# A change to a kernel

A Trainium2 kernel in raw Bass. Each change is traced through the code before it is run; then its result is given, and at the end why.

## The inputs

The reference program's inputs, by name, type and shape:

~~~text
L0_attn_x: float32 [2, 1024, 128]
L0_attn_Wq: float32 [6, 128, 128]
L0_attn_bq: float32 [6, 128]
L0_attn_Wk: float32 [6, 128, 128]
L0_attn_bk: float32 [6, 128]
L0_attn_Wv: float32 [6, 128, 128]
L0_attn_bv: float32 [6, 128]
L0_attn_Wo: float32 [6, 128, 128]
L0_attn_bo: float32 [6, 128]
L0_attn_W1: float32 [6, 128, 512]
L0_attn_b1: float32 [6, 512]
L0_attn_W2: float32 [6, 512, 128]
L0_attn_b2: float32 [6, 128]
L0_attn_ln1_g: float32 [6, 128]
L0_attn_ln1_b: float32 [6, 128]
L0_attn_ln2_g: float32 [6, 128]
L0_attn_ln2_b: float32 [6, 128]
L0_attn_lnf_g: float32 [128]
L0_attn_lnf_b: float32 [128]
L0_ffn_kernel: float32 [128, 128]
L0_ffn_bias: float32 [128]
L0_ffn_a: float32 [128, 16]
L0_ffn_b: float32 [16, 128]
~~~

## The kernel

This version passes the check below. Parts that the changes do not touch are left out, as marked.

~~~python
from contextlib import ExitStack
from itertools import groupby
import concourse.bass as bass
from concourse import mybir
F32 = mybir.dt.float32
F16 = mybir.dt.float16
BF16 = mybir.dt.bfloat16
ALU = mybir.AluOpType
ACT = mybir.ActivationFunctionType
AX_X = mybir.AxisListType.X
P = 128
L, B, T, D, HID, NH = 6, 2, 1024, 128, 512, 16
HD = D // NH
SETS = 4
AHEAD = 8
BUFS = 6
G = 32
BANK = 512
TILES = B * T // P
TB = T // P
HC = HID // P
KROWS = 101
MSCALE = 256.0
SCALE = float(HD) ** -0.5
EPS = 1e-5
def popcount(f):
    return bin(f).count("1")
def plan_chunks():
    pieces = [(0, 0, BANK), (0, BANK, BANK)]
    for f in sorted(range(1, G), key=popcount):
        pieces.append((f, 0, 32 << (5 - popcount(f))))
    plan, at = [], 0
    for f, q0, n in pieces:
        plan.append((at // BANK, at % BANK, f, q0, n))
        at += n
    return plan
PLAN = plan_chunks()
CHUNKS = PLAN[-1][0] + 1
NMAX = len(PLAN) - 2
def in_chunk(c):
    return [x[1:] for x in PLAN if x[0] == c]
def max_steps(stream, n):
    return sum(len(in_chunk(c)) for u, c in [x for x in stream if x[1] >= 2][:n])
def queries(ap, f, bits):
    runs = []
    for free, run in groupby([not (f >> i) & 1 for i in range(bits - 1, -1, -1)] + [True] * 5):
        runs.append((free, len(list(run))))
    names = "abcdefgh"[:len(runs)]
    v = ap.rearrange(f"p ({' '.join(names)}) -> p {' '.join(names)}",
                     **{k: 1 << n for k, (_, n) in zip(names, runs)})
    return v[(slice(None),) + tuple(slice(None) if free else 0 for free, _ in runs)]
def packed(ap, f, bits):
    runs = [len(list(run)) for free, run in
            groupby([not (f >> i) & 1 for i in range(bits - 1, -1, -1)] + [True] * 5) if free]
    names = "abcdefgh"[:len(runs)]
    return ap.rearrange(f"p ({' '.join(names)}) -> p {' '.join(names)}",
                        **{k: 1 << n for k, n in zip(names, runs)})
LAG = 2
EVAC = 4
FLOW = [(s, c) for s in range(SETS) for c in range(CHUNKS)]
MLP_AT = FLOW.index((1, 8))
FLOW[MLP_AT:MLP_AT] = [("f1", i) for i in range(2 * HC)]
END_AT = len(FLOW)
FLOW += [("end", i) for i in range(CHUNKS + AHEAD + 2)]
AT_INVERSE, AT_RATIO, AT_BIAS, AT_OUTPUT, AT_STATS_1 = (0, 5), (0, 11), (0, 12), (0, 13), (0, 14)
AT_NORM_1, AT_TURN_1 = (1, 3), (1, 5)
AT_MLP_2, AT_STATS_2, AT_NORM_2, AT_TURN_2 = (1, 8), (1, 15), (2, 3), (2, 5)
AT_PROJECT, AT_EM, AT_MASKED = (2, 8), (2, 14), (3, 0)
START_0 = (3, 0)
AT_BITS = [(0, 2), (0, 3), (0, 4), (0, 5), (0, 8), (0, 12), (1, 1), (1, 9), (1, 11), (1, 14), (2, 0)]
AT_CLIP, AT_WEIGH_C, AT_COUNT, AT_ADD_DEN, AT_ADD_NUM = (3, 3), (3, 5), (3, 7), (3, 11), (3, 14)
POOL_LO = {(0, 7), (0, 11), (1, 0), (1, 8), (1, 10), (1, 13), (2, 1), (2, 8), (2, 11), (2, 14), (3, 1), (3, 9), (3, 13)}
VALUES_AT = 2
TURN_LAG = 2
ROW_LAG, EXTRA_LAG = 1, 3
def at(place):
    return FLOW.index(place)
def first_passes(cur, tail, nxt):
    places = {}
    if cur:
        free = [i for i in range(END_AT) if tail or FLOW[i][0] != "f1"]
        chunks = [(1, c) for c in range(AHEAD, CHUNKS)] + [(u, c) for u in (2, 3) for c in range(CHUNKS)]
        places.update(zip(chunks, free))
    if nxt:
        start = at(START_0) if cur else END_AT
        for c in range(CHUNKS):
            places[0, c] = start + c
        for c in range(AHEAD):
            places[1, c] = max(start + CHUNKS, END_AT + VALUES_AT) + c
    return places
def products():
    places = {}
    for s in range(SETS):
        for c in range(CHUNKS):
            i = at((s, c)) + LAG
            if s:
                i = max(i, places[s - 1, CHUNKS - 1] + EVAC + c // 2)
            if places:
                i = max(i, last)
            places[s, c] = last = i
    return places
def value_moves(i):
    j = 2 * (i - END_AT - VALUES_AT)
    return (j, j + 1) if 0 <= j < CHUNKS else ()
def work_uses(cur, tail, nxt):
    uses = [[] for _ in FLOW]
    first = first_passes(cur, tail, nxt)
    if tail:
        for i in range(TB):
            uses[at(AT_OUTPUT) + i // 4].append(("o", i))
            uses[at(AT_MLP_2) + i].append(("f2", i))
        for g in range(2):
            uses[at(AT_TURN_1) + g].append(("t1", g))
            uses[at(AT_TURN_2) + g].append(("t2", g))
    for u in ([1, 2, 3] if cur else []) + ([0] if nxt else []):
        uses[first[u, CHUNKS - 1] + TURN_LAG].append(("turn", u))
        uses[first[u, CHUNKS - 1] + TURN_LAG + EXTRA_LAG].append(("e", u))
    for g in range(2):
        if cur:
            uses[at(AT_EM) + g].append(("em", g))
            uses[at(AT_MASKED) + g].append(("c", g))
        if nxt:
            uses[at(AT_PROJECT) + g].append(("q", g))
            uses[at(AT_PROJECT) + 2 + g].append(("k", g))
    return uses
def spread_places(first):
    places = {u: first[u, 0] - 4 for u in (2, 3) if (u, 0) in first}
    if (0, 0) in first:
        places[0] = first[0, 0] - 1
        places[1] = first[0, 0] + 4
    return places
def by_pool(s, c):
    return (s, c) in POOL_LO
def lo_count(s, c, pool):
    return sum(by_pool(i, j) == pool for i in range(s + 1) for j in range(CHUNKS) if (i, j) <= (s, c))
def work_order(cur, tail, nxt):
    order = []
    for place in work_uses(cur, tail, nxt):
        for kind, i in place:
            if kind not in ("o", "f2"):
                order.append((kind, i))
            elif i % 4 == 0:
                order.append((kind, i // 4))
    return order
def build(nc, x, wq, wk, wv, wo, w1, w2, acols, tcols, rows, lnf, fw, fbias, fa, fb,
          ident, masks, kextra, qextra, qrows, pos, nmask, out):
    with ExitStack() as ctx:
        def sb(name, shape, dt=F32):
            return ctx.enter_context(nc.sbuf_tensor(name, shape, dt))
        def psum(name, shape):
            return ctx.enter_context(nc.psum_tensor(name, shape, F32))
        def sem(name):
            return ctx.enter_context(nc.semaphore(name))
        s1 = psum("s1", [P, 2, BANK])
        s2 = psum("s2", [P, 2, BANK])
        sums = psum("sums", [P, T])
        work = psum("work", [P, 2, BANK])
        h = sb("h", [P, TILES, D])
        x1 = sb("x1", [P, TILES, D])
        xn = sb("xn", [P, TB, D])
        ht = sb("ht", [P, B * T])
        ysub = sb("ysub", [P, T])
        ylast = sb("ylast", [P, 1])
        csum = sb("csum", [P, T])
        q_hl = sb("q_hl", [P, 2, T], F16)
        k_hl = sb("k_hl", [P, 2, T], F16)
        qs = sb("qs", [P, SETS, T], F16)
        kst = sb("kst", [P, 2, T], F16)
        ks = sb("ks", [P, SETS, G, SETS, 32], F16)
        vb = sb("vb", [P, SETS, G, 96], BF16)
        sc = sb("sc", [P, 3, BANK], BF16)
        mrun = sb("mrun", [P, 2, T], BF16)
        mt = sb("mt", [P, 32])
        mx = sb("mx", [P, TB, 32], F16)
        mxe = sb("mxe", [P, TB, SETS, 4, HD], F16)
        probs = sb("probs", [P, BUFS, BANK])
        plo = sb("plo", [P, BUFS, BANK], BF16)
# ... lines 178 to 229 left out
        S = {n: sem(n) for n in names}
# ... lines 231 to 238 left out
        class Work:
            def __init__(self, cur, tail, nxt):
                self.order = work_order(cur is not None, tail is not None, nxt is not None)
            def bank(self, key):
                return work[:, self.order.index(key) % 2, :]
            def claim(self, eng, key):
                i = self.order.index(key)
                if i >= 2:
                    eng.wait_ge(work_free[i % 2], i // 2)
            def filled(self, eng, key):
                eng.wait_ge(work_full, self.order.index(key) + 1)
            def free(self, key):
                return work_free[self.order.index(key) % 2]
            def freed(self, eng, key):
                i = self.order.index(key)
                eng.wait_ge(work_free[i % 2], i // 2 + 1)
        def phases(eng, run):
            def end(n):
                eng.sem_inc(phase_in, 1)
                eng.wait_ge(phase_out, n)
                eng.sem_inc(phase_begun, 1)
# ... lines 260 to 272 left out
        def first_units(cur, nxt):
            return ([1, 2, 3] if cur is not None else []) + ([0] if nxt is not None else [])
        def stacks(cur, nxt):
            return ([2, 3] if cur is not None else []) + ([0, 1] if nxt is not None else [])
        def passes_at(cur, tb, nxt):
            places = {i: [] for i in range(len(FLOW))}
            stream = first_passes(cur is not None, tb is not None, nxt is not None)
            for x, i in stream.items():
                places[i].append(x)
            return places, list(stream)
        weigh_places = products()
        weigh_at = {i: [x for x, j in weigh_places.items() if j == i] for i in range(len(FLOW))}
        NPRE = {}
        pre_steps = (["amax", "amax_t", "amax_all", "amax_b", "scale", "q_div", "q_round", "q_clip",
# ... lines 287 to 305 left out
        def after(eng, step):
            eng.wait_ge(pre, NPRE[step])
        def prev(eng, step):
            if NPRE[step] > 1:
                eng.wait_ge(pre, NPRE[step] - 1)
        def value_block(j):
            a, i = divmod(j, 4)
            src = s2[32 * a:32 * a + 32, :, :].rearrange("p g (t s i d) -> p (g t) s i d", t=4, s=SETS, i=4)
            def place(part):
                c = 32 * part + HD * i
                return vb[32 * i:32 * i + 32, :, :, c:c + HD].rearrange("p s (t a) d -> p t a s d", a=4)[:, :, a, :, :]
            return src[:, :, :, i, :], place
        block = ctx.enter_context(nc.Block())
        @block.sync
# ... lines 320 to 331 left out
            def attn_weights(b, l):
                one = bass.ds(l, 1)
                for i, src in enumerate((wq, wk, wv)):
                    sp.dma_start(qkv_sb[:, b, i, :], src[one, :, :].rearrange("a p n -> (a p) n")).then_inc(attn_w[b], 16)
                sp.dma_start(acols_sb[:, b, :], acols[one, :, :].rearrange("a p n -> (a p) n")).then_inc(attn_w[b], 16)
            def tail_weights(l):
                one = bass.ds(l, 1)
                for dst, src in ((tcols_sb[:], tcols), (wo_sb[:], wo), (w1_sb[:], w1)):
                    sp.dma_start(dst, src[one, :, :].rearrange("a p n -> (a p) n")).then_inc(tail_w, 16)
                sp.dma_start(rows_sb[:].rearrange("p r d -> p (r d)"),
                             rows[one, :].rearrange("a n -> (a n)").partition_broadcast(P)).then_inc(tail_w, 16)
                sp.dma_start(w2_sb[:], w2[one, :, :].rearrange("a (c p) n -> p (a c) n", p=P)).then_inc(tail_w, 16)
            def restack(u, b):
                r = slice(32 * u, 32 * u + 32)
                for i, part in enumerate((0, 1, 0)):
                    sp.dma_start(kst[32 * i:32 * i + 32, u % 2, :], k_hl[r, part, :]).then_inc(k_in[u], 16)
                for i, part in enumerate((0, 0, 1)):
                    sp.dma_start(qs[32 * i:32 * i + 32, u, :], q_hl[r, part, :]).then_inc(q_in[u], 16)
# ... lines 350 to 370 left out
            def clear(n):
                sp.wait_ge(phase_in, 4 * n)
                sp.sem_inc(cleared, 1)
                sp.sem_clear(range(S[names[0]].num, S[names[-1]].num + 1))
                sp.sem_inc(phase_out, 1)
# ... lines 376 to 394 left out
        def _(pe):
            def transposes(b, g, dst):
                for i in range(4):
                    last = pe.transpose(dst[:, i * P:(i + 1) * P], xn[:, 4 * g + i, :], ident_sb[:])
                return last
            pe.wait_ge(consts_in, 16 * 14)
            after(pe, "amax")
# ... lines 402 to 408 left out
            def half_ffn(which, b):
                for g in range(2):
                    prev(pe, f"{which}{b}_t{g}")
                    transposes(b, g, work[:, g, :]).then_inc(pre, 1)
                for g in range(2):
                    prev(pe, f"{which}{b}_f{g}")
                    for i in range(4):
                        mm = pe.matmul(work[:, g, i * P:(i + 1) * P],
                                       ht[:, (b * TB + 4 * g + i) * P:][:, 0:P], weff[:],
                                       start=True, stop=True)
                    mm.then_inc(pre, 1)
# ... lines 420 to 424 left out
            def run(cur, tb, nxt, nl):
                W = Work(cur, tb, nxt)
# ... lines 427 to 430 left out
                def project(i, kind, g):
                    if i == 0 and g == 0:
                        pe.wait_ge(attn_w[nxt], 64 * nl + 64)
                        if tb is not None:
                            pe.wait_ge(ht_ready, 4)
                    W.claim(pe, (kind, g))
                    pe.matmul(W.bank((kind, g)), qkv_sb[:, nxt, i, :], ht[:, nxt * T + g * BANK:][:, 0:BANK],
                              start=True, stop=True).then_inc(work_full, 1)
                def values():
                    if cur is not None:
                        pe.wait_ge(p_ready, SETS * CHUNKS)
                    for t in range(TB):
                        mm = pe.matmul(s2[:, t // 4, (t % 4) * P:(t % 4 + 1) * P], ht[:, nxt * T + t * P:][:, 0:P],
                                       qkv_sb[:, nxt, 2, :], start=True, stop=True)
                    mm.then_inc(v_ready, 1)
                def scores(u, c, dst, nrows, ready):
                    for at, f, q0, n in in_chunk(c):
                        q = qs[0:nrows, u, :]
                        rhs = q[:, q0:q0 + n] if f == 0 else queries(q, f, 5)
                        o = dst[:, at:at + n] if f == 0 else packed(dst[:, at:at + n], f, 5)
                        mm = pe.matmul(o, ks[0:nrows, u, f, :, :].rearrange("p s j -> p (s j)"), rhs,
                                       start=True, stop=True)
                    mm.then_inc(ready, 1)
                def first_pass(u, c):
                    n = stream.index((u, c))
                    if c == 0:
                        pe.wait_ge(q_in[u], 48)
                        pe.wait_ge(stack_ready, stack.index(u) + 1)
                    if n >= 2:
                        pe.wait_ge(s1_free, n - 1)
                    scores(u, c, s1[:, c % 2, :], KROWS, s1_ready)
                def second_pass(u, c):
                    n = u * CHUNKS + c
                    if c == 0 and u:
                        pe.wait_ge(ext_done, u)
                    if n >= 2:
                        pe.wait_ge(p_ready, n - 1)
                    scores(u, c, s2[:, c % 2, :], P, s2_ready)
                def weigh(u, c):
                    n = u * CHUNKS + c
                    if c == 0 and u:
                        pe.wait_ge(pv_evac, 2 * u)
                        pe.wait_ge(num_sum, u)
                    pe.wait_ge(p_ready, n + 1)
                    pe.wait_ge(lo_pool if by_pool(u, c) else lo_dve, lo_count(u, c, by_pool(u, c)))
                    high = probs[:, n % BUFS, :].bitcast(BF16).rearrange("p (n two) -> p n two", two=2)[:, :, 1]
                    for k, weights in enumerate((high, plo[:, n % BUFS, :])):
                        for at, f, q0, cnt in in_chunk(c):
                            pr = weights[:, at:at + cnt]
                            lhs = vb[:, u, f, :]
                            if f == 0:
                                mm = pe.matmul(sums[0:96, q0:q0 + cnt], lhs, pr, start=(k == 0), stop=(k == 1),
                                               skip_group_check=True)
                                continue
                            halves = 1 if f & 16 else 2
                            for g in range(halves):
                                part = pr[:, g * (cnt // halves):(g + 1) * (cnt // halves)]
# ... lines 488 to 491 left out
                def turn_max(u):
                    W.claim(pe, ("turn", u))
                    k = [x for x in stream if x[1] >= 2].index((u, CHUNKS - 1))
                    pe.wait_ge(max_step, max_steps(stream, k + 1))
                    o = W.bank(("turn", u)).bitcast(BF16)
                    for t in range(TB):
                        mm = pe.transpose(o[:, t * P:(t + 1) * P], mrun[:, u % 2, t * P:(t + 1) * P], ident_b[:])
                    mm.then_inc(work_full, 1)
                def extras(u):
                    pe.wait_ge(mx_ready, first.index(u) + 1)
                    W.claim(pe, ("e", u))
                    o = W.bank(("e", u))
                    for t in range(TB):
                        r = slice(96, P) if t < 4 else slice(64, 96)
                        mm = pe.matmul(o[r, (t % 4) * P:(t % 4 + 1) * P], mx[:, t, :], ident_h[:],
                                       start=True, stop=True)
                    mm.then_inc(work_full, 1)
                def max_rows(g):
                    W.claim(pe, ("em", g))
                    for i in range(4):
                        t = 4 * g + i
                        mm = pe.matmul(W.bank(("em", g))[:, i * P:(i + 1) * P],
                                       mxe[:, t, :, :, :].rearrange("p s h d -> p (s h d)"), ident_h[:],
                                       start=True, stop=True)
                    mm.then_inc(work_full, 1)
                def masked_sums(g):
                    pe.wait_ge(y_ready, 1)
                    W.claim(pe, ("c", g))
                    pe.matmul(W.bank(("c", g)), qkv_sb[:, cur, 2, :], ysub[:, g * BANK:(g + 1) * BANK],
                              start=True, stop=True).then_inc(work_full, 1)
                def output(t):
                    g, i = divmod(t, 4)
                    if t == 0:
                        pe.wait_ge(att_ready, 1)
                    if i == 0:
                        W.claim(pe, ("o", g))
                    mm = pe.matmul(W.bank(("o", g))[:, i * P:(i + 1) * P], num[:, tb, t * P:(t + 1) * P], wo_sb[:],
                                   start=True, stop=True)
                    if i == 3:
                        mm.then_inc(work_full, 1)
                def turn(k, g):
                    pe.wait_ge(xn_ready, k)
                    W.claim(pe, (f"t{k}", g))
                    transposes(tb, g, W.bank((f"t{k}", g))).then_inc(work_full, 1)
                def mlp_1(i):
                    g, c = divmod(i, HC)
                    if i < 2 and cur is not None:
                        pe.wait_ge(p_ready, MLP_AT)
                    if i >= 2:
                        pe.wait_ge(hid_ready, i - 1)
                    pe.wait_ge(ht_ready, g + 1)
                    pe.matmul(s2[:, i % 2, :], w1_sb[:, c * P:(c + 1) * P],
                              ht[:, tb * T + g * BANK:][:, 0:BANK], start=True, stop=True).then_inc(f1_ready, 1)
                def mlp_2(t):
                    g, i = divmod(t, 4)
                    pe.wait_ge(hid_ready, HC * (g + 1))
                    if i == 0:
                        W.claim(pe, ("f2", g))
                    for c in range(HC):
                        mm = pe.matmul(W.bank(("f2", g))[:, i * P:(i + 1) * P], hid[:, c, t * P:(t + 1) * P],
                                       w2_sb[:, c, :], start=(c == 0), stop=(c == HC - 1))
                    if i == 3:
                        mm.then_inc(work_full, 1)
                for i, place in enumerate(FLOW):
                    if cur is not None and place[0] in range(SETS):
                        if tb is not None and i == MLP_AT + 2 * HC:
                            pe.wait_ge(hid_ready, 2 * HC)
# ... lines 559 to 566 left out
                    for use, k in uses[i]:
# ... lines 568 to 585 left out
                        if use == "k":
                            project(1, "k", k)
                    if nxt is not None and i == END_AT:
                        values()
            after(pe, "consts")
# ... lines 591 to 594 left out
        def _(act):
            def run(cur, tb, nxt, nl):
                W = Work(cur, tb, nxt)
                first = first_units(cur, nxt)
                lasts = first_passes(cur is not None, tb is not None, nxt is not None)
                e_at = {u: lasts[u, CHUNKS - 1] + TURN_LAG + EXTRA_LAG for u in first}
                def cast_hi(i, kind, dst, g):
                    if i == 0 and g == 0:
                        act.wait_ge(attn_w[nxt], 64 * nl + 64)
                    W.filled(act, (kind, g))
                    act.activation(dst[:, 0, g * BANK:(g + 1) * BANK], W.bank((kind, g)), ACT.Identity,
                                   bias=acols_sb[:, nxt, i:i + 1], scale=1.0).then_inc(hi_cast, 1)
                def copy_scores(u, c):
                    used = sum(x[-1] for x in in_chunk(c))
                    act.wait_ge(s1_ready, stream.index((u, c)) + 1)
                    if c < 2:
                        dst = mrun[:, u % 2, c * BANK:(c + 1) * BANK]
                    else:
                        k = [x for x in stream if x[1] >= 2].index((u, c))
                        if k >= 3:
                            act.wait_ge(max_step, max_steps(stream, k - 2))
                        dst = sc[:, k % 3, 0:used]
                    act.copy(dst, s1[:, c % 2, 0:used]).then_inc(s1_free, 1)
                def exp_scores(u, c):
                    n = u * CHUNKS + c
                    if n >= BUFS:
                        act.wait_ge(pv_done, n - BUFS + 1)
                    act.wait_ge(s2_ready, n + 1)
                    used = sum(x[-1] for x in in_chunk(c))
                    act.activation(probs[:, n % BUFS, 0:used], s2[:, c % 2, 0:used], ACT.Exp,
                                   scale=SCALE).then_inc(p_ready, 1)
                def take_sums(u):
                    act.wait_ge(pv_done, (u + 1) * CHUNKS)
                    r = slice(32 * u, 32 * u + 32)
                    act.copy(den[r, cur, :], sums[64:96, :]).then_inc(pv_evac, 1)
                    act.copy(num[r, cur, :], sums[32:64, :]).then_inc(pv_evac, 1)
                def extras(u):
                    W.filled(act, ("e", u))
                    n = first.index(u)
                    act.copy(qs[96:P, u, 0:BANK], W.bank(("e", u))[96:P, :])
                    act.copy(qs[96:P, u, BANK:T], W.bank(("e", u))[64:96, :]).then_inc(ext_done, 1)
                    act.wait_ge(ext_done, n + 1)
                    act.sem_inc(W.free(("e", u)), 1)
                def turned(k, g):
                    key = (f"t{k}", g)
                    W.filled(act, key)
                    act.activation(ht[:, tb * T + g * BANK:][:, 0:BANK], W.bank(key), ACT.Identity,
                                   bias=tcols_sb[:, 2 * k + 4:2 * k + 5],
                                   scale=tcols_sb[:, 2 * k + 3:2 * k + 4]).then_inc(ht_ready, 1)
                    act.wait_ge(ht_ready, 2 * k - 1 + g)
                    act.sem_inc(W.free(key), 1)
                def norm(k):
                    act.wait_ge(rstd_ready, k + 1)
                    for t in range(TB):
                        ins = act.activation(xn[:, t, :], h[:, tb * TB + t, :], ACT.Identity,
                                             bias=minus_mean[:, t:t + 1], scale=rstd[:, t:t + 1])
                    ins.then_inc(xn_ready, 1)
                def value_bias():
                    act.wait_ge(ratio_ready, 1)
                    act.activation(num[:, tb, :], num[:, tb, :], ACT.Identity, bias=bv_col,
                                   scale=1.0).then_inc(att_ready, 1)
                def gelu(i):
                    g, c = divmod(i, HC)
                    act.wait_ge(f1_ready, i + 1)
                    act.activation(hid[:, c, g * BANK:(g + 1) * BANK], s2[:, i % 2, :], ACT.Gelu,
                                   bias=tcols_sb[:, 1 + c:2 + c], scale=1.0).then_inc(hid_ready, 1)
                def masked_weights(g):
                    W.filled(act, ("em", g))
                    act.activation(em[:, g * BANK:(g + 1) * BANK], W.bank(("em", g)), ACT.Exp,
                                   scale=SCALE * MSCALE).then_inc(W.free(("em", g)), 1)
                def masked_sums(g):
                    W.filled(act, ("c", g))
                    act.copy(csum[:, g * BANK:(g + 1) * BANK], W.bank(("c", g))).then_inc(W.free(("c", g)), 1)
                def place_values(j):
                    if j == 0:
                        act.wait_ge(v_ready, 1)
                        if cur is not None:
                            act.wait_ge(pv_done, SETS * CHUNKS)
                    src, place = value_block(j)
                    act.copy(place(0), src).then_inc(vb_hi, 1)
                passes, stream = passes_at(cur, tb, nxt)
                for i, place in enumerate(FLOW):
                    if cur is not None and place[0] in range(SETS):
                        exp_scores(*place)
                    if tb is not None and place[0] == "f1":
                        gelu(place[1])
                    for u, c in passes[i]:
                        copy_scores(u, c)
                    if cur is not None:
                        for u in range(SETS):
                            if i == weigh_places[u, CHUNKS - 1] + (1 if u < SETS - 1 else VALUES_AT + 6):
                                take_sums(u)
                        if i - at(AT_EM) in (0, 1):
                            masked_weights(i - at(AT_EM))
                        if i - at(AT_MASKED) in (0, 1):
                            masked_sums(i - at(AT_MASKED))
                    for u in first:
                        if i == e_at[u] + 1:
                            extras(u)
                    if tb is not None:
                        if place == AT_BIAS:
                            value_bias()
                        if place == AT_NORM_1:
                            norm(0)
                        if place == AT_NORM_2:
                            norm(1)
                        if i - at(AT_TURN_1) in (0, 1):
                            turned(1, i - at(AT_TURN_1))
                        if i - at(AT_TURN_2) in (0, 1):
                            turned(2, i - at(AT_TURN_2))
                    if nxt is not None:
                        if i - at(AT_PROJECT) in (0, 1):
                            cast_hi(0, "q", q_hl, i - at(AT_PROJECT))
                        if i - at(AT_PROJECT) in (2, 3):
                            cast_hi(1, "k", k_hl, i - at(AT_PROJECT) - 2)
                        for j in value_moves(i):
                            place_values(j)
                if cur is not None:
                    act.wait_ge(pv_evac, 2 * SETS)
                    for g in range(2):
                        W.freed(act, ("c", g))
            after(act, "consts")
            phases(act, run)
        @block.gpsimd
        def _(pool):
            steps = [0]
            def done(ins):
                steps[0] += 1
                ins.then_inc(pool_step, 1)
                pool.wait_ge(pool_step, steps[0])
            pool.memset(mhalf[:], -0.5)
            def rsqrt(out_sem):
                done(pool.tensor_scalar(rstd[:], mv[:, :, 1], EPS, None, ALU.add))
                pool.tensor_tensor(rstd[:], rstd[:], mhalf[:], ALU.pow).then_inc(out_sem, 1)
            def outer_rsqrt(name):
                prev(pool, f"{name}_rstd")
                rsqrt(pre)
            for b in range(B):
                outer_rsqrt(f"in{b}")
                outer_rsqrt(f"ln{b}")
            pool.sem_clear(pool_step)
            def run(cur, tb, nxt, nl):
                W = Work(cur, tb, nxt)
                steps[0] = 0
                def split_weights(u, c):
                    n = u * CHUNKS + c
                    pool.wait_ge(pv_done, n - BUFS + 1)
                    pool.wait_ge(p_ready, n + 1)
                    used = sum(x[-1] for x in in_chunk(c))
                    w = probs[:, n % BUFS, 0:used]
                    high = w.bitcast(BF16).rearrange("p (n two) -> p n two", two=2)[:, :, 1]
                    pool.tensor_tensor(plo[:, n % BUFS, 0:used], w, high, ALU.subtract).then_inc(lo_pool, 1)
                def clip():
                    W.freed(pool, ("em", 0))
                    W.freed(pool, ("em", 1))
                    done(pool.tensor_scalar(em[:], em[:], 1.0, None, ALU.min))
                def weigh_c():
                    W.freed(pool, ("c", 0))
                    W.freed(pool, ("c", 1))
                    done(pool.tensor_tensor(csum[:], csum[:], em[:, ::-1], ALU.mult))
                def count_masked():
                    done(pool.tensor_tensor(em[:], em[:], nm[:], ALU.mult))
                def add_rows(dst, src, before):
                    if before:
                        pool.wait_ge(lo_pool, before)
                    done(pool.tensor_tensor(dst, dst, src, ALU.add))
                def add_den(r, b, before):
                    add_rows(den[r, b, :], em[r, :], before)
                    pool.sem_inc(den_sum, 1)
                def add_num(r, b, before):
                    add_rows(num[r, b, :], csum[r, ::-1], before)
                    pool.sem_inc(den_sum if b == cur else c_added, 1)
                def residual_bias():
                    if tb == 0:
                        done(pool.tensor_tensor(rows_sb[:, 3, :], rows_sb[:, 3, :], rows_sb[:, 1, :], ALU.add))
                    hb = h[:, tb * TB:(tb + 1) * TB, :]
                    done(pool.tensor_tensor(hb, hb, rows_sb[:, 0:1, :].to_broadcast([P, TB, D]), ALU.add))
                    pool.sem_inc(h_ready, 1)
                def norm(k):
                    pool.wait_ge(mv_ready, k + 1)
                    done(pool.tensor_scalar(minus_mean[:], mv[:, :, 0], -1.0, None, ALU.mult))
                    rsqrt(pool_step)
                    steps[0] += 1
                    pool.wait_ge(pool_step, steps[0])
                    pool.tensor_tensor(minus_mean[:], minus_mean[:], rstd[:], ALU.mult).then_inc(rstd_ready, 1)
                def affine(k):
                    hb = h[:, tb * TB:(tb + 1) * TB, :]
                    pool.wait_ge(xn_ready, k + 1)
                    done(pool.tensor_tensor(hb, xn[:], rows_sb[:, 2 + 2 * k:3 + 2 * k, :].to_broadcast([P, TB, D]), ALU.mult))
                    done(pool.tensor_tensor(hb, hb, rows_sb[:, 3 + 2 * k:4 + 2 * k, :].to_broadcast([P, TB, D]), ALU.add))
                    pool.sem_inc(h_ready, 1)
                def subset_sums(bit):
                    src = ht[:, cur * T:(cur + 1) * T] if bit == 0 else ysub[:]
                    vs = src.rearrange("p (a two c) -> p a two c", two=2, c=1 << bit)
                    vy = ysub[:].rearrange("p (a two c) -> p a two c", two=2, c=1 << bit)
                    if bit == 0:
                        pool.tensor_copy(vy[:, :, 0, :], vs[:, :, 0, :])
                    done(pool.tensor_tensor(vy[:, :, 1, :], vs[:, :, 1, :], vs[:, :, 0, :], ALU.add))
                def complements():
                    done(pool.tensor_copy(ylast[:], ysub[:, T - 1:T]))
                    pool.tensor_scalar(ysub[:], ysub[:], -1.0, ylast[:], ALU.mult, ALU.add).then_inc(y_ready, 1)
                if tb is not None:
                    residual_bias()
                    add_num(slice(96, P), tb, 0)
                for i, place in enumerate(FLOW):
                    if cur is not None:
                        if place[0] in range(SETS) and by_pool(*place):
                            split_weights(*place)
                        if place in AT_BITS[:-1]:
                            subset_sums(AT_BITS.index(place))
                        if place == AT_BITS[-1]:
                            complements()
                        if place == AT_CLIP:
                            clip()
                        if place == AT_WEIGH_C:
                            weigh_c()
                        if place == AT_COUNT:
                            count_masked()
                        if place == AT_ADD_DEN:
                            pool.wait_ge(pv_evac, 2 * (SETS - 1))
                            add_den(slice(0, 96), cur, lo_count(*AT_ADD_DEN, True))
                        if place == AT_ADD_NUM:
                            pool.wait_ge(num_sum, SETS - 1)
                            add_num(slice(0, 96), cur, lo_count(*AT_ADD_NUM, True))
                        if i == END_AT + VALUES_AT:
                            pool.wait_ge(pv_evac, 2 * SETS - 1)
                            add_den(slice(96, P), cur, len(POOL_LO))
                            pool.wait_ge(den_sum, 3)
                    if tb is not None:
                        if i == at(AT_STATS_1) + 1:
                            norm(0)
                        if place == AT_NORM_1:
                            affine(0)
                        if i == at(AT_STATS_2) + 1:
                            norm(1)
                        if place == AT_NORM_2:
                            affine(1)
            after(pool, "consts")
            phases(pool, run)
            steps[0] = 0
            for b in range(B):
                outer_rsqrt(f"fin{b}")
            for b in range(B):
                outer_rsqrt(f"out{b}")
        @block.vector
        def _(dve):
            steps = [0]
            def done(ins):
                steps[0] += 1
                ins.then_inc(dve_step, 1)
                dve.wait_ge(dve_step, steps[0])
            def tile_stats(b):
                for t in range(TB):
                    ins = dve.bn_stats(stats[:, t, :], h[:, b * TB + t, :])
                done(ins)
                for t in range(TB):
                    ins = dve.bn_aggr(mv[:, t, :], stats[:, t, :])
                return ins
            def normalize(src):
                for t in range(TB):
                    ins = dve.tensor_scalar(xn[:, t, :], src[:, t, :], mv[:, t, 0:1], rstd[:, t:t + 1],
                                            ALU.subtract, ALU.mult)
                return ins
            dve.wait_ge(consts_in, 16 * 14)
            done(dve.memset(one_row[:], 1.0))
            dve.tensor_reduce(qtmp[:, 0:1], fw_sb[:], AX_X, ALU.max, apply_absolute_value=True).then_inc(pre, 1)
            after(dve, "amax_t")
            dve.tensor_reduce(qtmp[0:1, 1:2], work[0:1, 0, 0:P], AX_X, ALU.max).then_inc(pre, 1)
            after(dve, "amax_b")
            dve.tensor_scalar(qtmp[:, 2:3], work[:, 0, 0:1], 1.0 / 7.0, None, ALU.mult).then_inc(pre, 1)
            after(dve, "scale")
            done(dve.reciprocal(qtmp[:, 3:4], qtmp[:, 2:3]))
            dve.tensor_scalar(weff[:], fw_sb[:], qtmp[:, 3:4], None, ALU.mult).then_inc(pre, 1)
            after(dve, "q_div")
            dve.tensor_scalar(weff[:], weff[:], 12582912.0, None, ALU.add).then_inc(pre, 1)
            after(dve, "q_round")
            done(dve.tensor_scalar(weff[:], weff[:], 12582912.0, -8.0, ALU.subtract, ALU.max))
            dve.tensor_scalar(weff[:], weff[:], 7.0, None, ALU.min).then_inc(pre, 1)
            after(dve, "q_clip")
            dve.tensor_scalar(weff[:], weff[:], qtmp[:, 2:3], None, ALU.mult).then_inc(pre, 1)
            after(dve, "fat_t")
            dve.tensor_copy(fat[0:16, :], work[0:16, 0, 0:P]).then_inc(pre, 1)
            after(dve, "lora")
            dve.tensor_tensor(weff[:], work[:, 0, 0:D], weff[:], ALU.add).then_inc(pre, 1)
            def tile_norm(name, b):
                tile_stats(b).then_inc(pre, 1)
                after(dve, f"{name}_rstd")
                normalize(h[:, b * TB:(b + 1) * TB, :]).then_inc(pre, 1)
            def turned(name, b):
                for g in range(2):
                    after(dve, f"{name}_t{g}")
                    dve.tensor_copy(ht[:, b * T + g * BANK:][:, 0:BANK], work[:, g, :]).then_inc(pre, 1)
            def half_ffn(which, b):
                hb = h[:, b * TB:(b + 1) * TB, :]
                prev(dve, f"{which}{b}_mv")
                tile_norm(f"{which}{b}", b)
                turned(f"{which}{b}", b)
                for g in range(2):
                    after(dve, f"{which}{b}_f{g}")
                    hg = h[:, b * TB + 4 * g:b * TB + 4 * g + 4, :].rearrange("p t d -> p (t d)")
                    dve.scalar_tensor_tensor(hg, work[:, g, :], 0.5, hg, ALU.mult, ALU.add).then_inc(pre, 1)
                after(dve, f"{which}{b}_fs1")
                dve.tensor_tensor(hb, hb, fbias_sb[:].unsqueeze(1).to_broadcast([P, TB, D]), ALU.add).then_inc(pre, 1)
                after(dve, f"{which}{b}_bias")
# ... lines 899 to 911 left out
            done(dve.tensor_copy(ident_b[:], ident_sb[:]))
            for s in range(SETS):
                done(dve.tensor_copy(vb[:, s, :, 64:96], head_block.unsqueeze(1).to_broadcast([P, G, 32])))
            for i in range(SETS):
                done(dve.tensor_copy(ks[96:P, i, :, :, :].rearrange("p g s j -> p g (s j)"),
                                     kext[96:P, :].unsqueeze(1).to_broadcast([32, G, P])))
            dve.sem_inc(pre, 1)
            dve.sem_clear(dve_step)
            def run(cur, tb, nxt, nl):
                W = Work(cur, tb, nxt)
# ... lines 922 to 924 left out
                lasts = first_passes(cur is not None, tb is not None, nxt is not None)
                row_at = {u: lasts[u, CHUNKS - 1] + TURN_LAG + ROW_LAG for u in first}
                def cast_lo(n, kind, dst, g):
                    if n == 0:
                        dve.wait_ge(attn_w[nxt], 64 * nl + 64)
                    c = slice(g * BANK, (g + 1) * BANK)
                    dve.wait_ge(hi_cast, n + 1)
                    dve.scalar_tensor_tensor(dst[:, 1, c], W.bank((kind, g)), acols_sb[:, nxt, n // 2:n // 2 + 1],
                                             dst[:, 0, c], ALU.add, ALU.subtract).then_inc(lo_cast, 1)
                    dve.wait_ge(lo_cast, n + 1)
                    dve.sem_inc(W.free((kind, g)), 1)
                def spread_keys(u):
                    dve.wait_ge(k_in[u], 48)
                    for i in range(SETS):
                        ins = dve.tensor_scalar(ks[0:96, u, :, i, :],
                                                kst[0:96, u % 2, :].rearrange("p (g j) -> p g j", g=G),
                                                head_of_row[0:96, i:i + 1], None, ALU.mult)
                    ins.then_inc(stack_ready, 1)
                def running_max(u, c):
                    dve.wait_ge(s1_free, stream.index((u, c)) + 1)
                    k = [x for x in stream if x[1] >= 2].index((u, c))
                    n = max_steps(stream, k)
                    for at, f, q0, cnt in in_chunk(c):
                        if n:
                            dve.wait_ge(max_step, n)
                        m = queries(mrun[:, u % 2, :], f, 5)
                        dve.tensor_tensor(m, packed(sc[:, k % 3, at:at + cnt], f, 5), m, ALU.max).then_inc(max_step, 1)
                        n += 1
                def split_weights(u, c):
                    n = u * CHUNKS + c
                    if n >= BUFS:
                        dve.wait_ge(pv_done, n - BUFS + 1)
                    dve.wait_ge(p_ready, n + 1)
                    used = sum(x[-1] for x in in_chunk(c))
                    w = probs[:, n % BUFS, 0:used]
                    high = w.bitcast(BF16).rearrange("p (n two) -> p n two", two=2)[:, :, 1]
                    dve.tensor_tensor(plo[:, n % BUFS, 0:used], w, high, ALU.subtract).then_inc(lo_dve, 1)
                def add_sums(u):
                    dve.wait_ge(pv_evac, 2 * u + 2)
                    r = slice(32 * u, 32 * u + 32)
                    dve.tensor_tensor(num[r, cur, :], sums[0:32, :], num[r, cur, :], ALU.add).then_inc(num_sum, 1)
                def row_max(u):
                    W.filled(dve, ("turn", u))
                    done(dve.tensor_reduce(mt[:], W.bank(("turn", u)).bitcast(BF16).rearrange("p (th j) -> p th j", j=32),
                                           AX_X, ALU.max))
                    dve.sem_inc(W.free(("turn", u)), 1)
                    v = mx[:, :, 5:9]
                    done(dve.scalar_tensor_tensor(v, mt[:].rearrange("p (t h) -> p t h", h=4), -1.0 / MSCALE,
                                                  floor_q.rearrange("p (t h) -> p t h", h=4), ALU.mult, ALU.min))
                    dve.tensor_copy(mxe[:, :, u, :, :], v.unsqueeze(3).to_broadcast([P, TB, 4, HD])).then_inc(mx_ready, 1)
                def invert():
                    dve.wait_ge(inverse_in, 16)
                    dve.reciprocal(inverse[:], inverse[:]).then_inc(inverted, 1)
                def ratio():
                    dve.wait_ge(c_added, 1)
                    dve.wait_ge(inverse_out, 16 * HD)
                    dve.tensor_tensor(num[:, tb, :], num[:, tb, :], den[:, tb, :], ALU.mult).then_inc(ratio_ready, 1)
                def add_product(k, g):
                    dve.wait_ge(h_ready, k + 1)
                    key = (("o", "f2")[k], g)
                    W.filled(dve, key)
                    hg = h[:, tb * TB + 4 * g:tb * TB + 4 * g + 4, :].rearrange("p t d -> p (t d)")
                    done(dve.tensor_tensor(hg, W.bank(key), hg, ALU.add))
                    dve.sem_inc(W.free(key), 1)
                    if g == 1:
                        tile_stats(tb).then_inc(mv_ready, 1)
                def low_values(j):
                    src, place = value_block(j)
                    dve.wait_ge(vb_hi, 4 * (j // 4) + 4)
                    dve.tensor_tensor(place(1), src, place(0), ALU.subtract).then_inc(vb_lo, 1)
                for i, place in enumerate(FLOW):
                    if cur is not None and place[0] in range(SETS) and not by_pool(*place):
                        split_weights(*place)
                    for u in first:
                        if i == row_at[u]:
                            row_max(u)
                    for u, c in passes[i]:
                        if c >= 2:
                            running_max(u, c)
                    if cur is not None:
                        for u in range(SETS):
                            if i == weigh_places[u, CHUNKS - 1] + (2 if u < SETS - 1 else VALUES_AT + 7):
                                add_sums(u)
                    for u in stacks(cur, nxt):
                        if i == spread_places(lasts)[u]:
                            spread_keys(u)
                    if tb is not None:
                        if place == AT_INVERSE:
                            invert()
                        if place == AT_RATIO:
                            ratio()
                        if i - at(AT_STATS_1) in (0, 1):
                            add_product(0, i - at(AT_STATS_1))
                        if i == at(AT_MLP_2) + 4:
                            add_product(1, 0)
                        if place == AT_STATS_2:
                            add_product(1, 1)
                    if nxt is not None:
                        n = i - at(AT_PROJECT)
                        if n in range(4):
                            cast_lo(n, "qk"[n // 2], (q_hl, k_hl)[n // 2], n % 2)
                        for j in value_moves(i):
                            low_values(j)
                if cur is not None:
                    dve.wait_ge(num_sum, SETS)
                if nxt is not None:
                    dve.wait_ge(vb_lo, CHUNKS)
                    dve.wait_ge(max_step, max_steps(stream, len(stream)))
            phases(dve, run)
            steps[0] = 0
            for b in range(B):
                hb = h[:, b * TB:(b + 1) * TB, :]
                prev(dve, f"fin{b}_mv")
                tile_norm(f"fin{b}", b)
                after(dve, f"fin{b}_xn")
                done(dve.tensor_tensor(xn[:], xn[:], lnf_sb[:, 0:1, :].to_broadcast([P, TB, D]), ALU.mult))
                dve.tensor_tensor(hb, xn[:], lnf_sb[:, 1:2, :].to_broadcast([P, TB, D]), ALU.add).then_inc(pre, 1)
                after(dve, f"fin{b}_h")
                dve.tensor_tensor(hb, hb, x1[:, b * TB:(b + 1) * TB, :], ALU.add).then_inc(pre, 1)
            for b in range(B):
                half_ffn("out", b)
_ARRAYS = {"x": "L0_attn_x", "wq": "L0_attn_Wq", "wk": "L0_attn_Wk", "wv": "L0_attn_Wv", "wo": "L0_attn_Wo",
           "w1": "L0_attn_W1", "w2": "L0_attn_W2", "fw": "L0_ffn_kernel", "fbias": "L0_ffn_bias",
           "fa": "L0_ffn_a", "fb": "L0_ffn_b"}
def _constants():
    import numpy as np
    p = np.arange(P)
    ident = np.eye(P, dtype=np.float32)
    masks = np.zeros((P, 68), np.float32)
    masks[:, 0:4] = (p[:, None] // HD % 4 == np.arange(4))
    masks[0, 4:8] = 3e38
    masks[:, 36:68] = (p[:, None] // 32 == np.arange(32) // HD)
    big = 32768.0
    bits = (np.arange(32)[:, None] >> np.arange(5)) & 1
    kextra = np.zeros((32, 4, 32), np.float16)
    kextra[0:5] = -big * bits.T[:, None, :]
    for i in range(4):
        kextra[5 + i, i] = MSCALE
    qextra = np.zeros((P, TB, 32), np.float16)
    qextra[:, :, 0:5] = big * bits[p % 32][:, None, :]
    qrows = np.zeros((32, T), np.float16)
    qrows[0:5] = big * bits[np.arange(T) % 32].T
    pos = np.arange(T)
    level = np.frexp((pos + 1).astype(np.float64))[1] - 1
    coord = (pos >> level) / 2.0 ** level
    div = np.exp(np.arange(0, D, 2, dtype=np.float64) * -(np.log(10000.0) / D))
    ang = pos[:, None].astype(np.float64) * div[None, :]
    pe = np.zeros((T, D), np.float32)
    pe[:, 0::2] = (np.sin(ang) * coord[:, None]).astype(np.float32)
    pe[:, 1::2] = (np.cos(ang) * coord[:, None]).astype(np.float32)
    nmask = np.array([T - (1 << (10 - popcount(q))) for q in range(T)], np.float32)
    return {"ident": ident, "masks": masks, "kextra": kextra.reshape(32, P), "qextra": qextra.reshape(P, -1),
            "qrows": qrows, "pos": pe, "nmask": nmask}
def kernel(**inputs):
# ... lines 1079 to 1091 left out
    aps = {k: nc.dram_tensor(f"in_{k}", v.shape, mybir.dt.from_np(v.dtype), kind="ExternalInput").ap()
           for k, v in a.items()}
    out = nc.dram_tensor("out_0", (B, T, D), F32, kind="ExternalOutput").ap()
    build(nc, out=out, **aps)
    r = run(nc, [{f"in_{k}": v for k, v in a.items()}], core_ids=[0])
    return r.results[0]["out_0"]
~~~

## The check

Each version is built for the chip and then run in the instruction-level simulator with its race detector on. The run must end, and the outputs must be finite and agree with the reference within bounds. A version can fail by a data race, a semaphore race, a deadlock, NaN or inf, wrong values, a read of memory that it has not written, or a refusal by the build. The simulator fills memory that was never written with NaN and refuses most reads of bytes that still belong to an earlier tile.

## Change 1, to the kernel above

~~~diff
--- before.py
+++ after.py
@@ -12,7 +12,7 @@
 L, B, T, D, HID, NH = 6, 2, 1024, 128, 512, 16
 HD = D // NH
 SETS = 4
-AHEAD = 8
+AHEAD = 6
 BUFS = 6
 G = 32
 BANK = 512
@@ -62,15 +62,16 @@
 FLOW[MLP_AT:MLP_AT] = [("f1", i) for i in range(2 * HC)]
 END_AT = len(FLOW)
 FLOW += [("end", i) for i in range(CHUNKS + AHEAD + 2)]
-AT_INVERSE, AT_RATIO, AT_BIAS, AT_OUTPUT, AT_STATS_1 = (0, 5), (0, 11), (0, 12), (0, 13), (0, 14)
+AT_INVERSE, AT_RATIO, AT_BIAS, AT_OUTPUT, AT_STATS_1 = (0, 5), (0, 10), (0, 11), (0, 12), (0, 13)
 AT_NORM_1, AT_TURN_1 = (1, 3), (1, 5)
 AT_MLP_2, AT_STATS_2, AT_NORM_2, AT_TURN_2 = (1, 8), (1, 15), (2, 3), (2, 5)
-AT_PROJECT, AT_EM, AT_MASKED = (2, 8), (2, 14), (3, 0)
+AT_PROJECT, AT_EM, AT_MASKED = (2, 8), (2, 15), (3, 1)
 START_0 = (3, 0)
 AT_BITS = [(0, 2), (0, 3), (0, 4), (0, 5), (0, 8), (0, 12), (1, 1), (1, 9), (1, 11), (1, 14), (2, 0)]
 AT_CLIP, AT_WEIGH_C, AT_COUNT, AT_ADD_DEN, AT_ADD_NUM = (3, 3), (3, 5), (3, 7), (3, 11), (3, 14)
 POOL_LO = {(0, 7), (0, 11), (1, 0), (1, 8), (1, 10), (1, 13), (2, 1), (2, 8), (2, 11), (2, 14), (3, 1), (3, 9), (3, 13)}
-VALUES_AT = 2
+VALUES_AT = 1
+LAST_SUMS_AT, AHEAD_AT, LAST_ADD_AT = 5, 5, 12
 TURN_LAG = 2
 ROW_LAG, EXTRA_LAG = 1, 3
 def at(place):
@@ -86,7 +87,7 @@
         for c in range(CHUNKS):
             places[0, c] = start + c
         for c in range(AHEAD):
-            places[1, c] = max(start + CHUNKS, END_AT + VALUES_AT) + c
+            places[1, c] = max(start + CHUNKS, END_AT + AHEAD_AT) + c
     return places
 def products():
     places = {}
@@ -100,8 +101,8 @@
             places[s, c] = last = i
     return places
 def value_moves(i):
-    j = 2 * (i - END_AT - VALUES_AT)
-    return (j, j + 1) if 0 <= j < CHUNKS else ()
+    j = 4 * (i - END_AT - VALUES_AT)
+    return range(j, j + 4) if 0 <= j < CHUNKS else ()
 def work_uses(cur, tail, nxt):
     uses = [[] for _ in FLOW]
     first = first_passes(cur, tail, nxt)
@@ -682,7 +683,7 @@
                         copy_scores(u, c)
                     if cur is not None:
                         for u in range(SETS):
-                            if i == weigh_places[u, CHUNKS - 1] + (1 if u < SETS - 1 else VALUES_AT + 6):
+                            if i == weigh_places[u, CHUNKS - 1] + (1 if u < SETS - 1 else LAST_SUMS_AT - LAG + 1):
                                 take_sums(u)
                         if i - at(AT_EM) in (0, 1):
                             masked_weights(i - at(AT_EM))
@@ -816,7 +817,7 @@
                         if place == AT_ADD_NUM:
                             pool.wait_ge(num_sum, SETS - 1)
                             add_num(slice(0, 96), cur, lo_count(*AT_ADD_NUM, True))
-                        if i == END_AT + VALUES_AT:
+                        if i == END_AT + LAST_SUMS_AT:
                             pool.wait_ge(pv_evac, 2 * SETS - 1)
                             add_den(slice(96, P), cur, len(POOL_LO))
                             pool.wait_ge(den_sum, 3)
@@ -1003,7 +1004,7 @@
                             running_max(u, c)
                     if cur is not None:
                         for u in range(SETS):
-                            if i == weigh_places[u, CHUNKS - 1] + (2 if u < SETS - 1 else VALUES_AT + 7):
+                            if i == weigh_places[u, CHUNKS - 1] + (2 if u < SETS - 1 else LAST_ADD_AT - LAG + 1):
                                 add_sums(u)
                     for u in stacks(cur, nxt):
                         if i == spread_places(lasts)[u]:
~~~

### Trace

1. Hunks in order.
 - `AHEAD` 8→6: FLOW length, `first_passes`, and through them `stream`, `s1` parity, `sc`, `mrun`, `work` order.
 - Places: ratio/bias/output/stats_1 one earlier; `AT_EM` (2,15), `AT_MASKED` (3,1); `VALUES_AT` 1; three new constants.
 - `first_passes`: (1,0..) starts at `END_AT + AHEAD_AT` at the earliest.
 - `value_moves`: four j per place; `s2`, `vb`, `vb_hi`, `vb_lo`.
 - ACT `take_sums(3)`, Pool `add_den(96..)`, DVE `add_sums(3)`: new places; `sums`, `num`, `den`, `pv_evac`.

2. Base numbers. The pieces total 7776 columns, so CHUNKS = 16, and chunk 15 holds 96 columns. FLOW: (0,c)=c, (1,0..7)=16..23, f1=24..31, (1,8..15)=32..39, (2,c)=40+c, (3,c)=56+c, END_AT=72. The tail adds 16+6+2=24, so indices run 0..95.

3. First passes, with tail: (1,6..15) at 0..9, (2,c) at 10..25, (3,c) at 26..41. Without tail, 24..31 are skipped: (2,15) at 33, (3,c) at 34..49. With nxt and cur: (0,c) at 56..71, (1,0..5) at max(72,77)=77..82. With nxt alone: (0,c) at 72..87, (1,c) at max(88,77)=88..93. Does any use fall off FLOW? With nxt alone, turn0 is 89, e0 is 92, ACT `extras(0)` is 93, DVE `row_max(0)` is 90. All ≤95. `add_sums(3)` at 84 also fits.

4. Every chunk of u=1 still appears once: 0..5 in the earlier run, 6..15 in the next, both from `AHEAD`. `s1` alternation: the stream starts at (1,6), bank 0; after (1,15), bank 1, comes (2,0), bank 0; after (0,15) comes (1,0), bank 0. Bank n equals bank n-2, so `s1_free, n - 1` guards the right one. An odd AHEAD would break this; 6 does not. `sc` goes by k%3 with its matching `max_step` wait.

5. Is `mrun` overwritten too soon? (3,0) at 26 writes slot 1 after ACT ran `extras(1)` at 15, which waited for e1, issued on PE after turn1. (0,0) at 56 follows `extras(2)` (31, or 39 without tail). (1,0) at 77 follows `extras(3)` (47 or 55). TensorE matmuls complete in program order by the Trainium skill's TensorE page, so seeing the later `work_full` covers the transposes. (2,0) at 10 meets the previous run's slot 0, across the phase boundary. Closed.

6. `work` order with tail: 0 turn1@11, 1 o0@12, 2 o1@13, 3 e1@14, 4 t1_0@21, 5 t1_1@22, 6 turn2@27, 7 e2@30, 8 f2_0@32, 9 f2_1@36, 10 turn3@43, 11 t2_0@45, 12 t2_1@46, 13 e3@46, 14..17 q0 q1 k0 k1@48..51, 18 em0@55, 19 em1@56, 20 c0@57, 21 c1@58, 22 turn0@73, 23 e0@76. Nothing lands inside f2's 32..39, so fill order equals list order.
 Claims: o1 needs turn1 freed (DVE `row_max` at 12); e1 needs o0 (DVE `add_product` at 13); t1_0 needs o1 (DVE 14); t1_1 needs e1 (ACT 15); turn2 and e2 need t1 (ACT 21, 22); f2_0 needs turn2 (DVE 28); f2_1 needs e2 (ACT 31); turn3 needs f2_0 (DVE 36); t2_0 needs f2_1 (DVE 39); t2_1 needs turn3 (DVE 44); e3 needs t2_0 (ACT 45); q0 needs t2_1 (ACT 46); q1 needs e3 (ACT 47). Each free sits at a place before the claimer's.

7. The attention output moved earlier. DVE `ratio` at 10 waits `c_added` (Pool, run start) and `inverse_out` (SP, left out). ACT `value_bias` at 11 waits `ratio_ready`; PE `output(0)` at 12 waits `att_ready`; DVE adds at 13 and 14 wait `h_ready` (Pool start) and `W.filled`. The second add issues `tile_stats` to `mv_ready`; Pool `norm(0)` at 14 waits it. The chain runs forward, and ACT `norm(0)` remains at 19.

8. `AT_EM` without tail is the tight spot. u=3 ends at 49, turn3 is at 51, e3 at 54, em at 55 and 56. Order: turn1, e1, turn2, e2, q0, q1, k0, turn3, k1, e3, em0, em1, indices 0..11. On ACT at 55, `masked_weights(0)` comes before `extras(3)`, whose place is e_at+1=55. Does this lock? em0 (10) claims the bank of k1 (8), freed by DVE `cast_lo` at 51, not by `extras(3)`. PE issues em0 at 55, ACT exps it, then runs `extras(3)`, which frees e3's bank for em1 (11) at 56 and sets `ext_done` to 3 for `second_pass(3,0)` at 56. No cycle.
 At 51 turn3 claims q1's bank (DVE 49), waits `max_step` from (3,15) at DVE 49, then k1 claims k0's (DVE 50). Closed.

9. Does em read finished maxima? `max_rows` has no own wait, but PE's earlier `extras(3)` waited `mx_ready` 3, written after `mxe[:, :, 3]`. Set 0 comes from the preceding run. DVE's rewrite of set 0 at 74 waits turn0's fill, later than em on PE. The c claims need em0 and em1 (ACT 55, 56); Pool `clip` at 59 and `weigh_c` at 61 wait by `freed` on em and c (ACT 57, 58).

10. Products: (0,15) at 17, (1,0) at 21, (1,15) at 41, (2,0) at 45, (2,15) at 57, (3,0) at 61, (3,15) at 73. Hence `take_sums(3)` is 73+4=77=END_AT+5, Pool is 77, `add_sums(3)` is 73+11=84=END_AT+12. Pool's `pv_evac` 7 is met by the den copy, ordered after six earlier increments on ACT's queue; the DVE add waits 8. ACT and DVE read different quadrants of `sums`, and sequentially. The end waits on `pv_evac` 8 and `num_sum` 4 remain, so the next run cannot overwrite `sums` or start the tail early.

11. Values. PE `values()` at 72 waits `p_ready` 64 before overwriting `s2`. ACT at 73 issues j=0..3, at 74 4..7, 75 8..11, 76 12..15: sixteen in all. j=0 waits `v_ready` and `pv_done` 64, so `vb` is free; that last product is PE's 73, later than values and dependent on nothing ACT does after 71. turn0, also at PE 73, waits DVE's step at 71. DVE `low_values(j)` waits `vb_hi, 4 * (j // 4) + 4`, so ACT has finished quadrant a of `s2` before DVE reads it. The skill's PSUM page counts collisions per bank and quadrant; ACT's next group is another quadrant. Four waits at one place are fed by ACT's same place.

12. End chain with cur and nxt: ACT 73 → DVE low 73 → DVE `row_max(0)` 74 (turn0 from PE 73) → PE e0 76 → PE (1,0) at 77 → ACT 77 copy, `take_sums`, `extras(0)` → DVE maxima 79..82 → add 84. No edge points back. With nxt alone ACT and DVE do the values at 73..76 while (0,1..4) stream: copies precede `place_values` on ACT, and `values()` at 72 waits on no current product.

13. Stacks: `spread_places` with tail gives 6, 22, 55, 60; without, 6, 30, 55, 60; order 2, 3, 0, 1 as `stack` has it, each before its first pass. `q_hl` and `k_hl` are rewritten from 48, after (3,0) at 26 or 34 consumed the restacks through `q_in` and `stack_ready`. At phase end DVE waits all `max_step` and `vb_lo` 16, so the last copy, (1,5), is observed before the clear. SP's waits and PE's inner dispatch are left out; no verdict is drawn from them.

14. Weighing. No fault found. The riskiest spot is ACT's `masked_weights(0)` ahead of `extras(3)` without a tail, closed by `W.claim(pe, ("em", g))` falling on k1's bank, which DVE frees. The forecast is a pass, with residual risk in the unseen SP lines.

Verdict before the run: it passes the check (chance of passing: 87 in 100).

### Result

The version passed the check.

## Why change 1 passed

A near version deadlocked:

~~~text
DeadlockException: Deadlock detected!
simulate(): machine quiescent with 18 timeline(s) still parked — deadlock:
  Core 0: PE waits for ACT, ACT waits for PE.
  The program has branches, so an instruction said to be still to come may never run.
  Core 0: PE is stuck at I-1201 (Matmult, kernel.py:514): work_free1 (Sem113) is 4 and must be >= 5. ACT I-5351 (Activation, kernel.py:664) would add 1, but ACT is
~~~

From that version to this one:

~~~diff
--- before.py
+++ after.py
@@ -66,5 +66,5 @@
 AT_NORM_1, AT_TURN_1 = (1, 3), (1, 5)
 AT_MLP_2, AT_STATS_2, AT_NORM_2, AT_TURN_2 = (1, 8), (1, 15), (2, 3), (2, 5)
-AT_PROJECT, AT_EM, AT_MASKED = (2, 8), (2, 14), (3, 0)
+AT_PROJECT, AT_EM, AT_MASKED = (2, 8), (2, 15), (3, 1)
 START_0 = (3, 0)
 AT_BITS = [(0, 2), (0, 3), (0, 4), (0, 5), (0, 8), (0, 12), (1, 1), (1, 9), (1, 11), (1, 14), (2, 0)]
~~~

The easiest place to break is a run without a tail, where the change to `AHEAD` moves the last extras. `(3, 15)` then sits at 49, so PE issues `("e", 3)` at 54 and ACT reaches `extras(3)` at 55. In that run's `work` order, k1 is index 8, e3 is 9, em0 is 10 and em1 is 11.

By `W.claim`, em1 needs e3's bank freed: `work_free[1]` must reach 11 // 2 = 5. Only four earlier users of bank 1 (indices 1, 3, 5 and 7) are freed by then. The fifth count is `act.sem_inc(W.free(("e", u)), 1)` in `extras(3)`.

With `AT_EM` at `(2, 14)`, ACT handles em0 at 54 and em1 at 55. The printed loop puts `masked_weights` ahead of `extras`, so ACT waits for em1's fill while PE waits for e3's free. This agrees with "work_free1 (Sem113) is 4 and must be >= 5". Counted from the marks of the left-out lines, plus the one line that the change adds, kernel.py:514 is the `pe.matmul` of `max_rows` and kernel.py:664 the `act.activation` of `masked_weights`; with bank 1 and a count of 5, that pair is em1's matmul and `masked_weights(1)`.

At `(2, 15)`, ACT meets only em0 before `extras(3)` at 55. em0's bank was freed by DVE for k1; em1 follows at 56. With `AHEAD = 8`, e3 was at 52 and `extras(3)` at 53, so `(2, 14)` was safe. The rule comes from the code: in-order waits and a two-bank claim.

On a chip. No chip run of this version is shown, and a pass in the simulator leaves that open.

The trace in hindsight. The forecast was right. Step 8 decided it: it worked out the run without a tail and showed that only em0 precedes `extras(3)` on ACT, while em1 waits for e3's bank.

Step 4 is false in "An odd AHEAD would break this": `stream` stays consecutive modulo two because `CHUNKS` is 16, so with `(1, 7)` first, bank 1 is followed by `(1, 8)` in bank 0, and position n still shares its bank with n-2. That remark has no bearing on the result, and an odd value was not run.

Steps 7 and 13 touch left-out SP lines and PE's left-out lines; the pass settles those doubts for the simulator only.

To carry over. When a lookahead change moves a user of a two-bank rotation, rebuild the claim order for the runs with and without a tail, and check on each engine that the free of use i-2 is issued before any wait for use i's fill.
